# A change to a kernel

A Trainium2 kernel in raw Bass. Each change is traced through the code before it is run; then its result is given, and at the end why.

## The inputs

The reference program's inputs, by name, type and shape:

~~~text
x: float32 [1, 1024, 128]
ctx_1024: float32 [1, 6404, 128]
L0_attn_norm_w: float32 [128]
L0_attn_op_w: float32 [128, 128]
L0_attn_op_b: float32 [128]
L0_attn_f_in_w: float32 [514, 64]
L0_attn_f_conv_w: float32 [384, 4]
L0_attn_f_conv_b: float32 [384]
L0_attn_f_dt_bias: float32 [2]
L0_attn_f_A_log: float32 [2]
L0_attn_f_D: float32 [2]
L0_attn_f_gnorm_w: float32 [128]
L0_attn_f_outp_w: float32 [64, 128]
L0_attn_b_in_w: float32 [514, 64]
L0_attn_b_conv_w: float32 [384, 4]
L0_attn_b_conv_b: float32 [384]
L0_attn_b_dt_bias: float32 [2]
L0_attn_b_A_log: float32 [2]
L0_attn_b_D: float32 [2]
L0_attn_b_gnorm_w: float32 [128]
L0_attn_b_outp_w: float32 [64, 128]
L0_xattn_gamma_media: float32 [128]
L0_xattn_beta_media: float32 [128]
L0_xattn_gamma_lat: float32 [128]
L0_xattn_beta_lat: float32 [128]
L0_xattn_Wq: float32 [128, 1024]
L0_xattn_bq: float32 [1024]
L0_xattn_Wkv: float32 [128, 2048]
L0_xattn_bkv: float32 [2048]
L0_xattn_Wo: float32 [1024, 128]
L0_xattn_bo: float32 [128]
L0_ffn_ln_gamma: float32 [128]
L0_ffn_ln_beta: float32 [128]
L0_ffn_router_w: float32 [128, 8]
L0_ffn_gate_up_w: float32 [8, 128, 1024]
L0_ffn_down_w: float32 [8, 512, 128]
L0_ffn_shared_gate_up_w: float32 [128, 256]
L0_ffn_shared_down_w: float32 [128, 128]
~~~

## The kernel

This version passes the check below. Parts that the changes do not touch are left out, as marked.

~~~python
import numpy as np
from contextlib import ExitStack
import concourse.bass as bass
from concourse import mybir
F32, F16, U32 = mybir.dt.float32, mybir.dt.float16, mybir.dt.uint32
ACT, ALU, AX = mybir.ActivationFunctionType, mybir.AluOpType, mybir.AxisListType
P = 128
D = 128
T = 1024
TC = T // P
CTX = 6404
CC = CTX // P
LEFT = CTX - CC * P
HD = 64
H = 8
E, F, FS = 8, 512, 128
EPS = 1e-5
NCH = 1 + TC + CC
LAT0, CTX0 = 1, 1 + TC
QB = 512
NBLK = H * T // QB
# ... lines 22 to 24 left out
XS, WS, HS = 16.0, 64.0, 4.0
# ... lines 26 to 36 left out
RING = 4
UPS = DOWNS = 3
DOWN0 = 2 + UPS
NPART = 6
HT = TC // 2
# ... lines 42 to 67 stand in the diff
    def __init__(self, i, k):
        self.i, self.k = i, k
def step_number(j, st):
    return NS * j + 6 * st.i + (LOOP0 + st.k) if isinstance(st, Turn) else NS * j + st
def place_of(st):
    return (LOOP0 + st.k, st.i) if isinstance(st, Turn) else (st, 0)
# ... lines 74 to 78 left out
def layer(nc, a, out):
    ctx = ExitStack()
    with ctx:
# ... lines 82 to 84 left out
        def sem(name):
            sems[name] = ctx.enter_context(nc.semaphore(name))
            return sems[name]
        def carve(arena):
            at = [0]
            def take(shape, dt=F32, p=P):
                n = int(np.prod(shape))
                words = n if dt != F16 else (n + 1) // 2
                v = arena[0:p, at[0]:at[0] + words]
                at[0] += words
                assert at[0] <= arena.shape[1], (at[0], arena.shape)
                if dt != F32:
                    v = v.bitcast(dt)
                if len(shape) > 1:
                    names = "abcde"[:len(shape)]
                    v = v.rearrange(f"p ({' '.join(names)}) -> p {' '.join(names)}",
                                    **{k: s for k, s in zip(names, shape)})
                return v
            return take
        PS = ctx.enter_context(nc.psum_tensor("PS", [P, 8, 512], F32))
        z_arena = sb("z_arena", [P, 4 * NCH * P // 2])
        take = carve(z_arena)
        Zhi, Zlo = take([NCH, P], F16), take([NCH, P], F16)
        ZThi, ZTlo = take([NCH * P], F16), take([NCH * P], F16)
        take = carve(z_arena)
# ... lines 110 to 112 left out
        take = carve(z_arena)
        xfT_1 = take([QB])
        xfhi_1, xflo_1 = take([QB], F16), take([QB], F16)
        hhi, hlo = take([2, 4, QB], F16), take([2, 4, QB], F16)
        shi, slo = take([QB], F16), take([QB], F16)
        gcl, sil, hid = take([RING, QB]), take([RING, QB]), take([RING, QB])
        xf_1 = take([HT, D])
        p_arena = sb("p_arena", [P, CC * P])
        take = carve(p_arena)
        ctx_sb = take([CC, P])
        take = carve(p_arena)
# ... lines 124 to 129 stand in the diff
        Wkv, Wo = take([2 * H * D]), take([H, D])
        take = carve(a_arena)
        A = take([4, 4, QB], F16)
        w_arena = sb("w_arena", [P, 15744])
        take = carve(w_arena)
        GUhi, GUlo = take([E, 2 * F], F16), take([E, 2 * F], F16)
        DNhi, DNlo = take([E, 4, D], F16), take([E, 4, D], F16)
# ... lines 137 to 139 left out
        take = carve(w_arena)
# ... lines 141 to 158 left out
        take = carve(ah_arena)
        AHhi, AHlo = take([H, 2, D], F16), take([H, 2, D], F16)
        take = carve(ah_arena)
        xs2 = take([TC, 2, 2, HD])
        VO = sb("VO", [P, H, 2, D + 2])
        wt_arena = sb("wt_arena", [P, 2 * 5 * P])
        take = carve(wt_arena)
# ... lines 166 to 169 left out
        take = carve(wt_arena)
        WT = take([2, 5 * P])
        take = carve(wt_arena)
        xfhi_0, xflo_0 = take([QB], F16), take([QB], F16)
        lg, cb, cb2 = take([2, HT, E]), take([2, HT, E]), take([2, HT, E])
        mx8, ix8, ixf = take([2, HT, 8]), take([2, HT, 8], U32), take([2, HT, 8])
        ex, wts = take([2, HT]), take([2, 2, HT])
        yi, ui = take([2 * HT], U32), take([2 * HT])
        AH32 = sb("AH32", [P, 2, D])
        acc = sb("acc", [P, TC, D])
        m_arena = sb("m_arena", [P, T])
        take = carve(m_arena)
        Bm, Xw = take([2, 2, P]), take([2, 2, P])
        take = carve(m_arena)
        zl = take([TC, D])
        take = carve(m_arena)
        xf_0, xfT_0 = take([HT, D]), take([QB])
        xf, xfT, xfhi, xflo = (xf_0, xf_1), (xfT_0, xfT_1), (xfhi_0, xfhi_1), (xflo_0, xflo_1)
        R0, R00 = sb("R0", [1, 2, QB]), sb("R00", [1, 2, QB])
        I32, J32, ones, Epat = (sb(n, [P, P]) for n in ("I32", "J32", "ones", "Epat"))
        I16, J16 = sb("I16", [P, P], F16), sb("J16", [P, P], F16)
# ... lines 191 to 204 left out
        iota8 = sb("iota8", [P, E])
        rw = sb("rw", [P, E])
        rt = sb("rt", [P, 6, TC])
        V = {n: vecs[:, i:i + 1] for i, n in enumerate(
# ... lines 209 to 214 left out
        consts = sem("consts")
# ... lines 216 to 226 left out
        diag_ready, ss_ps, yo_used = sem("diag_ready"), sem("ss_ps"), sem("yo_used")
# ... lines 228 to 234 left out
        a_ps, a_hi, a_lo, r0_done = sem("a_ps"), sem("a_hi"), sem("a_lo"), sem("r0_done")
        mx_done, mx_read, m_col, m_neg, m_row = sem("mx_done"), sem("mx_read"), sem("m_col"), sem("m_neg"), sem("m_row")
        row_sum, row_hi, row_lo = sem("row_sum"), sem("row_hi"), sem("row_lo")
        qk_done, hi_ready, p32_ready, lo_ready = sem("qk_done"), sem("hi_ready"), sem("p32_ready"), sem("lo_ready")
        pv_done, u_evac, o_ps, o_rd, o_acc = sem("pv_done"), sem("u_evac"), sem("o_ps"), sem("o_rd"), sem("o_acc")
        w_scaled, w_head = sem("w_scaled"), sem("w_head")
# ... lines 241 to 247 stand in the diff
        def heads_of(v):
            return v.rearrange("p (h d) -> p h d", h=2)
        def doubled(v):
            return heads_of(v).unsqueeze(2).to_broadcast([P, 2, 2, HD])
        def bcast_row(v, n):
            return v.rearrange("(o d) -> o d", o=1).to_broadcast([n, v.shape[0]])
# ... lines 254 to 261 left out
        for q, m in enumerate(dirs):
            lo, hi = HD * q, HD * q + HD
# ... lines 264 to 296 left out
        def halves_of(bank, at=0):
# ... lines 298 to 314 left out
        def row_bank(b):
            return 4 if isinstance(b, int) and b == 0 else 6
        def left_columns(zt):
# ... lines 318 to 323 stand in the diff
            for hi, lo in (dst[0:2], dst[2:4]):
                if len(hi.shape) == 3:
                    hi, lo = (x.rearrange("p i d -> p (i d)") for x in (hi, lo))
                for o in range(0, hi.shape[1], piece):
                    w = min(piece, hi.shape[1] - o)
# ... lines 329 to 331 left out
        def _(sp):
# ... lines 333 to 336 left out
            for s_part, part in zip(ld_ctx, ct):
                sp.dma_start(*part).then_inc(s_part, 16)
            loads(sp, ld_mw, mw)
            loads(sp, ld_aw, aw)
            sp.dma_start(Wq, a["Wq"]).then_inc(ld_b, 16)
# ... lines 342 to 347 stand in the diff
            sp.wait_ge(zlT_v, 2)
            sp.wait_ge(z_lo, N_HI + 1)
            for e in range(E + 1):
                if e >= 2:
                    sp.wait_ge(stage_used, NPART * (e - 1))
                b = stage[:, e % 2]
                if e < E:
                    sp.dma_start(b[:, 0:2 * F], a["gate_up_w"][e]).then_inc(ld_st[e % 2], 16)
                    sp.dma_start(b[:, 2 * F:].rearrange("p (i d) -> p i d", i=4),
                                 a["down_w"][e].rearrange("(i p) d -> p i d", p=P)).then_inc(ld_st[e % 2], 16)
# ... lines 358 to 363 stand in the diff
            sp.wait_ge(stored, 16 * TC)
        @block.gpsimd
        def _(pool):
            g = nc.gpsimd
            n = [0]
            def settle(ins):
                n[0] += 1
                ins.then_inc(pool_step, 1)
                pool.wait_ge(pool_step, n[0])
# ... lines 373 to 375 left out
            g.affine_select(out=J32[:], in_=J32[:], compare_op=ALU.not_equal, fill=1.0, base=1 - P,
                            pattern=[[1, P]], channel_multiplier=1)
            settle(g.affine_select(out=I32[:], in_=I32[:], compare_op=ALU.not_equal, fill=1.0, base=0,
                                   pattern=[[-1, P]], channel_multiplier=1))
# ... lines 380 to 465 left out
            for e in range(E + 1):
                pool.wait_ge(ld_st[e % 2], 32 * (e // 2) + 32)
                pairs = (GUhi[:, e], GUlo[:, e], DNhi[:, e], DNlo[:, e]) if e < E else (SGhi, SGlo, SDhi, SDlo)
                for k, (src, hi, lo) in enumerate(stage_parts(e % 2, pairs)):
                    n_piece = NPART * e + k + 1
                    g.tensor_scalar(src, src, WS, 0.0, ALU.mult, ALU.add).then_inc(w_scaled, 1)
                    pool.wait_ge(w_scaled, n_piece)
                    g.tensor_copy(hi, src).then_inc(w_head, 1)
                    pool.wait_ge(w_head, n_piece)
                    g.tensor_tensor(lo, src, hi, ALU.subtract).then_inc(stage_used, 1)
# ... lines 476 to 491 stand in the diff
            def root(k):
# ... lines 493 to 591 left out
            def wide_act(h):
# ... lines 593 to 595 left out
                s.copy(WT[:, h % 2, 0:3 * P], PS[:, W_BANKS(h)[0], 0:3 * P]).then_inc(wt_sb, 1)
                act.wait_ge(wt_ps, 2 * h + 2)
                s.copy(WT[:, h % 2, 3 * P:5 * P], PS[:, W_BANKS(h)[1], 0:2 * P]).then_inc(wt_sb, 1)
            def joint_act(h):
                act.wait_ge(ah_ps, h + 1)
                b = PS[:, W_BANKS(h)[2], :].rearrange("p (k g d) -> p k g d", k=2, g=2)
# ... lines 602 to 607 stand in the diff
            def turned_keys(i, dst, done):
                c0, w = (KV_GROUPS + [(0, 1)])[i]
                bank = high_bank(i) if dst is ZThi else low_bank(i)
                act.wait_ge(zt_ps, (0 if dst is ZThi else N_KEYS) + i + 1)
                if c0:
                    s.copy(dst[:, c0 * P:(c0 + w) * P], PS[:, bank, 0:w * P]).then_inc(done, 1)
# ... lines 614 to 710 left out
            def silu(u, k):
                act.wait_ge(f_clip, u + 1)
                if not (isinstance(u, int) and u < RING):
                    act.wait_ge(f_hid, u + (1 - RING))
                s.activation(sil[:, k % RING], gcl[:, k % RING], ACT.Silu, scale=1 / (XS * WS)).then_inc(f_silu, 1)
            def high(u, k, dst, freed):
# ... lines 717 to 754 stand in the diff
            v = nc.vector
            n = [0]
            def settle(ins):
                n[0] += 1
                ins.then_inc(dve_step, 1)
                dve.wait_ge(dve_step, n[0])
            def inv_root(k, w, var, mul=1.0, add=EPS, twice=False):
                first = v.tensor_scalar(rs[:, 0, 0:w], var, mul, add, ALU.mult, ALU.add)
                if twice:
                    first = v.tensor_scalar(rs[:, 0, w:2 * w], var, 1.0 + EPS, EPS * EPS, ALU.mult, ALU.add)
# ... lines 765 to 914 left out
            for c in range(TC):
# ... lines 916 to 935 left out
                elif c == 4:
                    dve.wait_ge(ld_mw, N_MW)
                    v.scalar_tensor_tensor(out=x_sb, in0=x_sb, scalar=2.0, in1=opb[:].unsqueeze(1).to_broadcast([P, TC, D]),
                                           op0=ALU.mult, op1=ALU.add)
                elif c == 5:
                    dve.wait_ge(ld_aw, N_AW)
                    for g, k in enumerate("ml"):
# ... lines 943 to 948 stand in the diff
            dve.wait_ge(out_evac, TC)
            dve.wait_ge(z_scaled, CC + 1)
            v.memset(zl[:, :, 0:1], ZS)
            dve.wait_ge(ss_ps, 1)
# ... lines 953 to 1075 left out
            def turned_low(half):
                dve.wait_ge(xf_hi, half + 1)
                v.scalar_tensor_tensor(out=xflo[half], in0=xfT[half], scalar=XS, in1=xfhi[half], op0=ALU.mult,
                                       op1=ALU.subtract).then_inc(xf_lo, 1)
            def route(half, piece):
                m, l = mx8[:, half], lg[:, half]
                wide = lambda x: x.unsqueeze(2).to_broadcast([P, HT, E])
                if piece == 0:
                    for t in range(HT):
                        last = v.max(m[:, t], l[:, t])
                    settle(last)
                elif piece == 1:
                    for t in range(HT):
                        last = v.max_index(ix8[:, half, t], m[:, t], l[:, t])
                    settle(last)
                elif piece == 2:
                    v.tensor_copy(ixf[:, half], ix8[:, half])
                    v.tensor_tensor(ex[:, half].unsqueeze(2), m[:, :, 1:2], m[:, :, 0:1], ALU.subtract).then_inc(rt_v, 1)
                elif piece == 3:
                    dve.wait_ge(rt_a, half + 1)
                    settle(v.tensor_scalar(wts[:, half, 0], ex[:, half], 1.0, HS * WS, ALU.add, ALU.mult))
                    settle(v.reciprocal(wts[:, half, 0], wts[:, half, 0]))
                    settle(v.tensor_tensor(wts[:, half, 1], wts[:, half, 0], ex[:, half], ALU.mult))
                elif piece < 6:
                    k, dst = piece - 4, (cb, cb2)[piece - 4][:, half]
                    settle(v.tensor_tensor(dst, iota8[:].unsqueeze(1).to_broadcast([P, HT, E]),
                                           ixf[:, half, :, k:k + 1].to_broadcast([P, HT, E]), ALU.is_equal))
                    settle(v.tensor_tensor(dst, dst, wide(wts[:, half, k]), ALU.mult))
                else:
                    settle(v.tensor_tensor(cb[:, half], cb[:, half], cb2[:, half], ALU.add))
# ... lines 1106 to 1179 left out
            project_acc(NBLK - 1, 0)
            project_acc(NBLK - 1, 1)
            def clip(u, k):
                dve.wait_ge(f_gate, u + 1)
                if not (isinstance(u, int) and u < RING):
# ... lines 1185 to 1282 stand in the diff
                last = v.bn_aggr(mv[:, t, :], st6[:, t, :])
            settle(last)
            inv_root(4, HT, mv[:, 0:HT, 1])
            for t in ALL_TILES:
                norm_row(xf[1][:, t, :], acc[:, HT + t, :], t).then_inc(fin, 1)
        @block.tensor
        def _(pe):
            t = nc.tensor
            def mm(o, l, r, start=True, stop=True):
                return t.matmul(o, l, r, start=start, stop=stop)
# ... lines 1293 to 1679 left out
            def turned_low(i):
                c0, w = (KV_GROUPS + [(0, 1)])[i]
                pe.wait_ge(z_lo, (c0 - CTX0 + w - 1) // HIW + 2 if c0 else 1)
                if i >= 1:
                    pe.wait_ge(zt_lo, i if low_bank(i) == low_bank(i - 1) else i - 1)
                turned_keys(i, Zlo, low_bank(i))
# ... lines 1686 to 1731 left out
            def gate_up(u, k, hi, lo, at, o, half):
                if o == 0 and u >= 2:
                    pe.wait_ge(f_clip, u - 1)
                if o == 1 and u >= UPS:
                    pe.wait_ge(f_hid, u + 1 - UPS)
                xh, xl = xfhi[half], xflo[half]
                bank, c = PS[:, 2 + u % UPS if o else u % 2], slice(at, at + P)
                mm(bank, hi[:, c], xh, stop=False)
                mm(bank, hi[:, c], xl, start=False, stop=False)
                mm(bank, lo[:, c], xh, start=False).then_inc((f_gate, f_up)[o], 1)
            def down(n, ready, hid_hi, hid_lo, his, los):
                pe.wait_ge(f_lo, ready)
                if n >= DOWNS:
                    pe.wait_ge(dn_acc, n + 1 - DOWNS)
                o = PS[:, DOWN0 + n % DOWNS, 0:P]
                for i in range(len(his)):
                    mm(o, hid_hi[i], his[i], start=i == 0, stop=False)
# ... lines 1749 to 1784 stand in the diff
                    pe.wait_ge(xf_lo, 2)
                else:
                    pe.wait_ge(stage_used, NPART * E + 2)
                for o in range(2):
# ... lines 1789 to 1818 stand in the diff
    "L0_xattn_beta_lat": "beta_lat", "L0_xattn_Wq": "Wq", "L0_xattn_bq": "bq", "L0_xattn_Wkv": "Wkv",
# ... lines 1820 to 1824 left out
def kernel(**inputs):
# ... lines 1826 to 1830 left out
    def dram(name):
        x = _np.ascontiguousarray(inputs[name])
        arrays[f"in_{name}"] = x
        return nc.dram_tensor(f"in_{name}", x.shape, mybir.dt.from_np(x.dtype), kind="ExternalInput").ap()
# ... lines 1835 to 1840 left out
~~~

## The check

Each version is built for the chip and then run in the instruction-level simulator with its race detector on. The run must end, and the outputs must be finite and agree with the reference within bounds. A version can fail by a data race, a semaphore race, a deadlock, NaN or inf, wrong values, a read of memory that it has not written, or a refusal by the build. The simulator fills memory that was never written with NaN and refuses most reads of bytes that still belong to an earlier tile. The race detector takes semaphore waits and drains, with what follows from them, as order. Queue order serves between TensorE's matmuls and transposes, except in the row-tile case below; on another engine it does not order a compute instruction's write after an earlier compute instruction's read, whatever the distance. It also counts as data races, when nothing orders them, two engines on one PSUM bank and 32-partition quadrant, reads included; two matmuls from different row tiles of one tiling mode into one bank and quadrant; and two Pool instructions in which different Q7 cores both read or both write the same 16 partitions, the cores being counted from each operand's start partition. A wait on an engine's compute instruction covers its earlier compute instructions. Most reads of SBUF or PSUM bytes last written under another tensor's name are refused, padding included.

## Change 1, to the kernel above

~~~diff
--- before.py
+++ after.py
@@ -42,26 +42,33 @@
 UNITS = 1 + 4 * E
 def unit_of(half, e, i):
     return UNITS * half + 1 + 4 * e + i
-def tile_of(half, e, t):
-    if half:
-        return 42 + 4 * e + t
-    return 4 + 4 * e + t if isinstance(e, int) and e == 0 else 9 + t if isinstance(e, int) and e == 1 else 6 + 4 * e + t
+def tile_of(e, t):
+    if isinstance(e, int) and e < 4:
+        return (4, 9, 14, 19)[e] + t
+    return 25 + 4 * (e - 4) + t
 def shared_tile(half, t):
-    return 38 * half + t
-TURNED, ROUTED = 8, 13
-NTILES = tile_of(1, E - 1, HT - 1) + 1
+    return 41 * half + t
+TURNED, ROUTED, COUNTED, ROWS = 8, 13, 18, (23, 24)
+NTILES = shared_tile(1, HT - 1) + 1
 ALL_TILES = range(HT)
-def tiles_at(half, e, i):
+SLOTS = 15
+ROW = 2 * D + 4
+def tiles_at(e, i):
     plain = {0: ([("own", -2, 2)], [("own", -2, 3)]), 1: ([], []), 2: ([], [("own", -1, 0)]), 3: ([], [("own", -1, 1)])}
-    first = {(0, 0): {0: ([], []), 2: ([("shared", 0, 0)], [("shared", 0, 1)]), 3: ([("shared", 0, 2)], [("shared", 0, 3)])},
-             (0, 1): {0: ([], [])},
-             (0, 2): {1: ([], [("turned", 0, 0)])},
-             (0, 3): {1: ([], [("routed", 0, 0)])},
-             (1, 0): {0: ([], []), 1: ([], [("other", E - 1, 0)]), 2: ([], [("other", E - 1, 1)]),
-                      3: ([("other", E - 1, 2)], [("other", E - 1, 3)])},
-             (1, 1): {0: ([("shared", 0, 0)], [("shared", 0, 1)]), 1: ([("shared", 0, 2)], [("shared", 0, 3)])}}
-    return first.get((half, e) if isinstance(e, int) else None, {}).get(i, plain[i])
+    first = {0: {0: ([], []), 2: ([("shared", 0, 0)], [("shared", 0, 1)]), 3: ([("shared", 0, 2)], [("shared", 0, 3)])},
+             1: {0: ([], [])},
+             2: {1: ([], [("turned", 0, 0)])},
+             3: {1: ([], [("routed", 0, 0)])},
+             4: {1: ([], [("counted", 0, 0)])},
+             5: {1: ([("rows", 0, 0)], [("rows", 1, 0)])}}
+    return first.get(e, {}).get(i, plain[i])
 BEFORE_SHARED = ([("other", E - 2, 2)], [("other", E - 2, 3)])
+BEHIND_SHARED = {0: ([("other", E - 1, 0)], [("other", E - 1, 1)]), 1: ([("other", E - 1, 2)], [("other", E - 1, 3)]),
+                 2: ([("shared", 0, 0), ("shared", 0, 1)], [("shared", 0, 2), ("shared", 0, 3)])}
+def unit_of_slots(i):
+    return UNITS + 1 + i
+def up_bank(u):
+    return 2 + u % UPS if u <= UNITS else 2 + (u + 1) % 2
 def is_latent(chunk):
     return LAT0 <= chunk < CTX0
 class Turn:
@@ -124,6 +131,19 @@
         Phi, Plo = take([3, 2 * QB], F16), take([3, 2 * QB], F16)
         P32 = take([2, 2 * QB])
         U_sb = take([2, QB])
+        take = carve(p_arena)
+        xrow = take([2, HT, ROW], F16)
+        xg_sb = take([SLOTS, ROW], F16)
+        xt, yw = take([3, 2, P], F16), take([3, 2, P], F16)
+        Cs, slot_iota, zrow = take([3, QB], F16), take([QB], F16), take([P], F16)
+        tokid, oh, cnt = take([HT]), take([2, HT, E]), take([HT, E])
+        rk, pf, place_in, pr = take([2, HT, E]), take([HT, E]), take([HT, E]), take([2, HT, E])
+        posf, posu = take([2, HT]), take([2, HT], U32)
+        ntu, ntf, incl, begin = take([E], U32), take([E]), take([E]), take([E])
+        reach, etf, etu = take([SLOTS, E]), take([SLOTS]), take([SLOTS], U32)
+        xrow_f = xrow.rearrange('p k t n -> p (k t n)').bitcast(F32).rearrange('p (k t n) -> p k t n', k=2, t=HT)
+        xg_f = xg_sb.rearrange('p i n -> p (i n)').bitcast(F32).rearrange('p (i n) -> p i n', i=SLOTS)
+        xg_dram = nc.dram_tensor("xg_dram", (SLOTS * P, ROW // 2), F32, kind="Internal").ap()
         a_arena = sb("a_arena", [P, 4 * 4 * QB // 2])
         take = carve(a_arena)
         zs_b = take([TC, P])
@@ -241,7 +261,12 @@
         xf_ready, xfT_ps, xfT_v, xf_hi, xf_lo = sem("xf_ready"), sem("xfT_ps"), sem("xfT_v"), sem("xf_hi"), sem("xf_lo")
         rt_ps, rt_read, rt_v, rt_a = sem("rt_ps"), sem("rt_read"), sem("rt_v"), sem("rt_a")
         f_gate, f_up, f_clip, f_silu, f_hid, f_hi, f_lo = (sem(n) for n in ("f_gate", "f_up", "f_clip", "f_silu", "f_hid", "f_hi", "f_lo"))
-        dn_ps, dn_acc, last_lo = sem("dn_ps"), sem("dn_acc"), sem("last_lo")
+        dn_ps, dn_acc = sem("dn_ps"), sem("dn_acc")
+        xg_zero, strict_ready, slot_consts = sem("xg_zero"), sem("strict_ready"), sem("slot_consts")
+        cnt_ready, et_ready, rows_ready = sem("cnt_ready"), sem("et_ready"), sem("rows_ready")
+        sent = sem("sent")
+        xg_ld = [sem(f"xg_ld{k}") for k in range(3)]
+        xt_ps, xt_sb, c_ready, y_ps, y_hi, y_lo, comb_ps = (sem(n) for n in ("xt_ps", "xt_sb", "c_ready", "y_ps", "y_hi", "y_lo", "comb_ps"))
         acc_ready = sem("acc_ready")
         fin, stored, sq_st = sem("fin"), sem("stored"), sem("sq_st")
         block = ctx.enter_context(nc.Block())
@@ -318,6 +343,10 @@
             return zt[:, 0:96].rearrange("p (g n) -> p g n", n=32)[:, :, 0:LEFT]
         def W_BANKS(h):
             return (4, 5, 6 + h % 2) if h < EARLY else (6, 7, 5)
+        SLOT_PARTS = [range(0, 3), range(3, 9), range(9, SLOTS)]
+        hh_hi, hh_lo = (h.rearrange("p a i n -> p (a i) n") for h in (hhi, hlo))
+        def part_of(i):
+            return [i in r for r in SLOT_PARTS].index(True)
         def stage_parts(par, dst):
             piece = 256
             at = 0
@@ -342,6 +371,9 @@
             sp.dma_start(brow[0:1, :], bcast_row(a["bq"], 1)).then_inc(ld_b, 16)
             sp.dma_start(brow[1:3, :], a["bkv"].rearrange("(r n) -> r n", r=2)).then_inc(ld_b, 16)
             loads(sp, ld_fv, fv)
+            sp.wait_ge(consts, 2)
+            sp.dma_start(xg_dram.rearrange("(p i) n -> p (i n)", p=P),
+                         VO[:].rearrange("p h g n -> p (h g n)")[:, 0:SLOTS * ROW // 2]).then_inc(xg_zero, 16)
             sp.wait_ge(z_lo, 1)
             sp.dma_start(Zhi[32:32 + LEFT, 0, :], Zlo[0:LEFT, 0, :]).then_inc(left_st, 16)
             sp.dma_start(Zhi[64:64 + LEFT, 0, :], Zhi[0:LEFT, 0, :]).then_inc(left_st, 16)
@@ -358,6 +390,10 @@
                 else:
                     sp.dma_start(b[:, 0:2 * FS], a["shared_gate_up_w"]).then_inc(ld_st[e % 2], 16)
                     sp.dma_start(b[:, 2 * FS:2 * FS + D], a["shared_down_w"]).then_inc(ld_st[e % 2], 16)
+            sp.wait_ge(sent, 16 * 2 * HT)
+            for k, r in enumerate(SLOT_PARTS):
+                sp.dma_start(xg_f[:, r.start:r.stop, :],
+                             xg_dram.rearrange("(i p) n -> p i n", p=P)[:, r.start:r.stop, :]).then_inc(xg_ld[k], 16)
             for c in range(TC):
                 sp.wait_ge(fin, c + 1)
                 sp.dma_start(outr[:, c, :], xf[c // HT][:, c % HT, :]).then_inc(stored, 16)
@@ -476,16 +512,34 @@
             def hidden_low(u, k, lo, hi):
                 pool.wait_ge(f_hi, u + 1)
                 g.tensor_tensor(lo, hid[:, k % RING], hi, ALU.subtract).then_inc(f_lo, 1)
-            def expert_low(half, e, par, blocks=4):
-                for i in range(blocks):
-                    hidden_low(unit_of(half, e, i), half + 1 + i, hlo[:, par, i], hhi[:, par, i])
-            for half in range(2):
-                hidden_low(UNITS * half, half, slo, shi)
-                with pool.Fori(0, E // 2 - half) as pair:
-                    for par in range(2):
-                        expert_low(half, 2 * pair + par, par)
-            for e in (E - 2, E - 1):
-                expert_low(1, e, e % 2, 4 if e < E - 1 else 3)
+            pool.wait_ge(ss_ps, 1)
+            g.affine_select(out=J32[:], in_=ones[:], compare_op=ALU.is_gt, fill=0.0, base=0,
+                            pattern=[[1, P]], channel_multiplier=-1).then_inc(strict_ready, 1)
+            pool.wait_ge(o_acc, 2 * NBLK)
+            g.iota(slot_iota, [[1, QB]], base=0, channel_multiplier=0, allow_small_or_imprecise_dtypes=True)
+            g.iota(tokid, [[P, HT]], base=0, channel_multiplier=1, allow_small_or_imprecise_dtypes=True)
+            g.memset(zrow, 0.0).then_inc(slot_consts, 1)
+            def expert_low(e, par, send=()):
+                for i in range(4):
+                    hidden_low(unit_of(0, e, i), 1 + i, hlo[:, par, i], hhi[:, par, i])
+                    if i < len(send):
+                        send_rows(*send[i])
+            def send_rows(k, t):
+                if (k, t) == (0, 0):
+                    pool.wait_ge(rows_ready, 1)
+                    pool.wait_ge(xg_zero, 16)
+                g.indirect_dma_start(xg_dram, bass.IndirectOffsetOnAxis(ap=posu[:, k, t:t + 1], axis=0), xrow_f[:, k, t, :],
+                                     None).then_inc(sent, 16)
+            hidden_low(0, 0, slo, shi)
+            with pool.Fori(0, 3) as pair:
+                for par in range(2):
+                    expert_low(2 * pair + par, par)
+            for e in (6, 7):
+                expert_low(e, e % 2, [(e - 6, t) for t in range(HT)])
+            hidden_low(UNITS, 1, slo, shi)
+            for i in range(SLOTS):
+                u = unit_of_slots(i)
+                hidden_low(u, u, hh_lo[:, i % 8], hh_hi[:, i % 8])
         @block.scalar
         def _(act):
             s = nc.scalar
@@ -602,6 +656,8 @@
                 scale = AHS * AS / ZS * float(D) ** -0.5
                 if h:
                     act.wait_ge(ah_lo, h)
+                else:
+                    act.wait_ge(xg_zero, 16)
                 s.activation(AH32[:], b[:, 0], ACT.Copy, scale=scale).then_inc(ah_f32, 1)
                 s.activation(AHhi[:, h], b[:, 0], ACT.Copy, scale=scale).then_inc(ah_sb, 1)
                 s.copy(VO[:, h, :, 0:D], b[:, 1]).then_inc(ah_sb, 1)
@@ -717,38 +773,52 @@
                 act.wait_ge(f_hid, u + 1)
                 after(act, dn_ps, freed)
                 s.copy(dst, hid[:, k % RING]).then_inc(f_hi, 1)
-            def expert_high(half, e, par, i):
-                static = isinstance(e, int)
-                if static and e < 2:
-                    freed = tile_of(0, E - 2 + e, HT - 1) + 1 if half else 0
-                else:
-                    freed = tile_of(half, e - 2, HT - 1) + 1
-                high(unit_of(half, e, i), half + 1 + i, hhi[:, par, i], freed)
-            def shared_act(half):
-                silu(UNITS * half, half)
-                if half:
-                    expert_high(0, E - 1, 1, 3)
-            def expert_act(half, e, par):
+            def expert_high(e, par, i):
+                freed = 0 if isinstance(e, int) and e < 2 else tile_of(e - 2, HT - 1) + 1
+                high(unit_of(0, e, i), 1 + i, hhi[:, par, i], freed)
+            def expert_act(e, par):
                 for i in range(4):
-                    silu(unit_of(half, e, i), half + 1 + i)
+                    silu(unit_of(0, e, i), 1 + i)
                     if i:
-                        expert_high(half, e, par, i - 1)
-                    elif isinstance(e, int) and e == 0:
-                        high(UNITS * half, half, shi, shared_tile(0, HT - 1) + 1 if half else 0)
+                        expert_high(e, par, i - 1)
+                    elif e == 0:
+                        high(0, 0, shi, 0)
                     else:
-                        expert_high(half, e - 1, 1 - par, 3)
-                    if half == 0 and isinstance(e, int) and (e, i) == (2, 3):
+                        expert_high(e - 1, 1 - par, 3)
+                    if (e, i) == (2, 3):
                         half_act(1, 0)
-                    if half == 0 and isinstance(e, int) and (e, i) == (4, 2):
+                    if (e, i) == (4, 2):
                         half_act(1, 1)
                         s.activation(rt[:, 5, 0:1], iota8[:, 0:1], ACT.Silu)
-            shared_act(0)
+            def slots_turned(i):
+                act.wait_ge(xt_ps, i + 1)
+                if i >= 3:
+                    act.wait_ge(f_up, unit_of_slots(i - 3) + 1)
+                s.copy(xt[:, i % 3], PS[:, 4, 0:2 * P].rearrange("p (k n) -> p k n", k=2)).then_inc(xt_sb, 1)
+            def weighed_high(i):
+                act.wait_ge(y_ps, i + 1)
+                if i >= 3:
+                    act.wait_ge(comb_ps, i - 2)
+                s.activation(yw[:, i % 3, 0], PS[:, 5 + i % 2, 0:P], ACT.Copy,
+                             scale=xg_f[:, i, D + 1:D + 2]).then_inc(y_hi, 1)
+            silu(0, 0)
             for e in range(E):
-                expert_act(0, e, e % 2)
-            shared_act(1)
-            for e in range(E):
-                expert_act(1, e, e % 2)
-            expert_high(1, E - 1, 1, 3)
+                expert_act(e, e % 2)
+            silu(UNITS, 1)
+            expert_high(E - 1, 1, 3)
+            slots_turned(0)
+            high(UNITS, 1, shi, shared_tile(0, HT - 1) + 1)
+            for i in range(SLOTS + 3):
+                if i + 1 < SLOTS:
+                    slots_turned(i + 1)
+                if i < SLOTS:
+                    silu(unit_of_slots(i), unit_of_slots(i))
+                if i >= 3:
+                    weighed_high(i - 3)
+                if i < SLOTS:
+                    if i >= 8:
+                        act.wait_ge(y_ps, i - 7)
+                    high(unit_of_slots(i), unit_of_slots(i), hh_hi[:, i % 8], tile_of(E - 2 + i // 4, HT - 1) + 1 if i < 8 else 0)
             root(4)
         @block.vector
         def _(dve):
@@ -943,6 +1013,7 @@
                         settle(v.tensor_scalar(Tm[:, g], Epat[:], V["g_" + k], None, ALU.mult))
                         v.tensor_copy(Tm[:, g, 0:1], V["b_" + k]).then_inc(t_ready, 1)
                 elif c == 6:
+                    dve.wait_ge(xg_zero, 16)
                     for h in range(H):
                         last = v.tensor_copy(VO[:, h, :, D:D + 1], I32[:, 0:1].unsqueeze(1).to_broadcast([P, 2, 1]))
                     last.then_inc(t_ready, 1)
@@ -1185,98 +1256,162 @@
                     dve.wait_ge(f_silu, u + (1 - RING))
                 lim = 10.0 * XS * WS
                 v.tensor_scalar(gcl[:, k % RING], PS[:, u % 2], lim, -lim, ALU.min, ALU.max).then_inc(f_clip, 1)
-            def hidden(u, k):
+            def hidden(u, k, bank=None):
                 dve.wait_ge(f_silu, u + 1)
                 dve.wait_ge(f_up, u + 1)
                 if not (isinstance(u, int) and u < RING):
                     dve.wait_ge(f_hi, u + (1 - RING))
                     dve.wait_ge(f_lo, u + (1 - RING))
-                v.scalar_tensor_tensor(out=hid[:, k % RING], in0=PS[:, 2 + u % UPS], scalar=HS / (XS * WS),
+                v.scalar_tensor_tensor(out=hid[:, k % RING], in0=PS[:, 2 + u % UPS if bank is None else bank], scalar=HS / (XS * WS),
                                        in1=sil[:, k % RING], op0=ALU.mult, op1=ALU.mult).then_inc(f_hid, 1)
-            def down_acc(n, c, share, bank=None):
+            def down_acc(n, c, share):
                 dve.wait_ge(dn_ps, n + 1)
                 if n >= 2:
                     dve.wait_ge(dn_acc, n - 1)
-                bank = DOWN0 + n % DOWNS if bank is None else bank
-                v.scalar_tensor_tensor(out=acc[:, c, :], in0=PS[:, bank, 0:P], scalar=share,
+                v.scalar_tensor_tensor(out=acc[:, c, :], in0=PS[:, DOWN0 + n % DOWNS, 0:P], scalar=share,
                                        in1=acc[:, c, :], op0=ALU.mult, op1=ALU.add).then_inc(dn_acc, 1)
-            def expert_acc(half, e, t, bank=None):
-                down_acc(tile_of(half, e, t), HT * half + t, cb[:, half, t, e:e + 1], bank)
+            def expert_acc(e, t):
+                down_acc(tile_of(e, t), t, cb[:, 0, t, e:e + 1])
+            def bank_of(n):
+                return PS[:, DOWN0 + n % DOWNS]
+            def tile_read(n):
+                dve.wait_ge(dn_acc, n)
+                v.memset(ui[:, 0:1], 0.0).then_inc(dn_acc, 1)
             def tile_dve(half, e, kind, k, t):
                 if kind == "own":
-                    expert_acc(half, e + k, t)
+                    expert_acc(e + k, t)
                 elif kind == "other":
-                    expert_acc(0, k, t)
+                    expert_acc(k, t)
                 elif kind == "shared":
                     down_acc(shared_tile(half, t), HT * half + t, 1 / (HS * WS))
                 elif kind == "turned":
                     dve.wait_ge(dn_ps, TURNED + 1)
                     turned(1, DOWN0 + TURNED % DOWNS).then_inc(xfT_v, 1)
                     dve.wait_ge(xfT_v, 2)
-                    dve.wait_ge(dn_acc, TURNED)
-                    v.memset(ui[:, 0:1], 0.0).then_inc(dn_acc, 1)
+                    tile_read(TURNED)
+                elif kind == "routed":
+                    dve.wait_ge(dn_ps, ROUTED + 1)
+                    v.tensor_copy(lg[:, 1], bank_of(ROUTED)[:, 0:HT * E].rearrange("p (c e) -> p c e", c=HT)).then_inc(rt_read, 1)
+                    dve.wait_ge(rt_read, 2)
+                    tile_read(ROUTED)
+                elif kind == "counted":
+                    dve.wait_ge(dn_ps, COUNTED + 1)
+                    settle(v.tensor_copy(rk.rearrange("p a t e -> p (a t e)"), bank_of(COUNTED)[:, 0:2 * HT * E]))
+                    tile_read(COUNTED)
                 else:
-                    dve.wait_ge(dn_ps, ROUTED + 1)
-                    v.tensor_copy(lg[:, 1], PS[:, DOWN0 + ROUTED % DOWNS, 0:HT * E].rearrange("p (c e) -> p c e", c=HT)).then_inc(rt_read, 1)
-                    dve.wait_ge(rt_read, 2)
-                    dve.wait_ge(dn_acc, ROUTED)
-                    v.memset(ui[:, 0:1], 0.0).then_inc(dn_acc, 1)
-            def side_work(half, e, i):
+                    dve.wait_ge(dn_ps, ROWS[k] + 1)
+                    settle(v.tensor_copy(xrow[:, :, :, k * D:(k + 1) * D],
+                                         bank_of(ROWS[k]).rearrange("p (t n) -> p t n", t=HT).unsqueeze(1).to_broadcast([P, 2, HT, D])))
+                    tile_read(ROWS[k])
+            def hot(piece):
+                if piece == 0:
+                    for k in range(2):
+                        last = v.tensor_tensor(oh[:, k], iota8[:].unsqueeze(1).to_broadcast([P, HT, E]),
+                                               ixf[:, 1, :, k:k + 1].to_broadcast([P, HT, E]), ALU.is_equal)
+                    settle(last)
+                    v.tensor_tensor(cnt, oh[:, 0], oh[:, 1], ALU.add).then_inc(cnt_ready, 1)
+                elif piece == 1:
+                    settle(v.tensor_copy(pf[:, 0], rk[:, 1, 0]))
+                    for t in range(1, HT):
+                        settle(v.tensor_tensor(pf[:, t], pf[:, t - 1], rk[:, 1, t], ALU.add))
+                elif piece == 2:
+                    settle(v.tensor_scalar(ntu, pf[:, HT - 1], float(P - 1), None, ALU.add))
+                    settle(v.tensor_scalar(ntu, ntu, 7, None, ALU.logical_shift_right))
+                    settle(v.tensor_copy(ntf, ntu))
+                    settle(v.tensor_tensor_scan(incl, ones[:, 0:E], ntf, 0.0, ALU.mult, ALU.add))
+                elif piece == 3:
+                    settle(v.tensor_tensor(begin, incl, ntf, ALU.subtract))
+                    settle(v.tensor_scalar(begin, begin, float(P), None, ALU.mult))
+                    settle(v.tensor_tensor(place_in, rk[:, 0], begin.unsqueeze(1).to_broadcast([P, HT, E]), ALU.add))
+                    settle(v.tensor_tensor(place_in[:, 1:HT], place_in[:, 1:HT], pf[:, 0:HT - 1], ALU.add))
+                elif piece == 4:
+                    settle(v.tensor_tensor(pr, oh, place_in.unsqueeze(1).to_broadcast([P, 2, HT, E]), ALU.mult))
+                    settle(v.tensor_reduce(posf.unsqueeze(3), pr, AX.X, ALU.add))
+                    settle(v.tensor_copy(posu, posf))
+                elif piece == 5:
+                    dve.wait_ge(slot_consts, 1)
+                    v.tensor_copy(xrow_f[:, :, :, D], tokid.unsqueeze(1).to_broadcast([P, 2, HT]))
+                    v.tensor_copy(xrow_f[:, :, :, D + 1], wts[:, 1]).then_inc(rows_ready, 1)
+                else:
+                    settle(v.tensor_tensor(reach[0:1], incl[0:1].unsqueeze(1).to_broadcast([1, SLOTS, E]),
+                                           slot_iota[0:1, 0:SLOTS].unsqueeze(2).to_broadcast([1, SLOTS, E]), ALU.is_le))
+                    settle(v.tensor_reduce(etf[0:1].unsqueeze(2), reach[0:1], AX.X, ALU.add))
+                    v.tensor_scalar(etu[0:1], etf[0:1], float(E - 1), None, ALU.min).then_inc(et_ready, 1)
+            def side_work(e, i):
                 at = 4 * e + i
-                if half == 0:
-                    if at == 0:
-                        dve.wait_ge(o_acc, 2 * NBLK)
-                    if at < 8:
-                        half_norm(1, at)
-                    elif at == 12:
-                        turned_low(1)
-                    elif at in (13, 14):
-                        half_norm(1, at - 5)
-                    elif 15 <= at < 18:
-                        route(1, at - 15)
-                    elif 21 <= at < 25:
-                        route(1, at - 18)
-                elif 5 <= at < 13:
-                    if at == 5:
+                if at == 0:
+                    dve.wait_ge(o_acc, 2 * NBLK)
+                if at < 8:
+                    half_norm(1, at)
+                elif at == 12:
+                    turned_low(1)
+                elif at in (13, 14):
+                    half_norm(1, at - 5)
+                elif at == 15:
+                    route(1, 0)
+                    route(1, 1)
+                elif at == 16:
+                    route(1, 2)
+                    settle(v.memset(ui[:, 0:1], 0.0))
+                    hot(0)
+                elif at in (18, 19, 20):
+                    hot(at - 17)
+                elif at == 21:
+                    hot(4)
+                    route(1, 3)
+                elif at == 22:
+                    hot(5)
+                elif at == 24:
+                    hot(6)
+            def expert_dve(e):
+                for i in range(4):
+                    clip(unit_of(0, e, i), 1 + i)
+                    if i:
+                        tiles, of = tiles_at(e, i - 1), e
+                    elif e == 0:
+                        tiles, of = ([], []), e
+                    else:
+                        tiles, of = tiles_at(e - 1, 3), e - 1
+                    for kind, k, t in sum(tiles, []):
+                        tile_dve(0, of, kind, k, t)
+                    hidden(unit_of(0, e, i) - 1, i)
+                    side_work(e, i)
+            def choice(i):
+                dve.wait_ge(xg_ld[part_of(i)], 16)
+                if i >= 3:
+                    dve.wait_ge(comb_ps, i - 2)
+                v.tensor_scalar(Cs[:, i % 3], slot_iota, xg_f[:, i, D:D + 1], None, ALU.is_equal).then_inc(c_ready, 1)
+            def weighed_low(i):
+                dve.wait_ge(y_hi, i + 1)
+                v.scalar_tensor_tensor(out=yw[:, i % 3, 1], in0=PS[:, 5 + i % 2, 0:P], scalar=xg_f[:, i, D + 1:D + 2],
+                                       in1=yw[:, i % 3, 0], op0=ALU.mult, op1=ALU.subtract).then_inc(y_lo, 1)
+            clip(0, 0)
+            for e in range(E):
+                expert_dve(e)
+            clip(UNITS, 1)
+            hidden(UNITS - 1, UNITS - 1)
+            for kind, k, t in sum(tiles_at(E - 1, 3), []) + sum(BEFORE_SHARED, []):
+                tile_dve(0, E - 1, kind, k, t)
+            hidden(UNITS, UNITS)
+            for i in range(SLOTS):
+                u = unit_of_slots(i)
+                clip(u, u)
+                choice(i)
+                if i >= 3:
+                    weighed_low(i - 3)
+                for kind, k, t in sum(BEHIND_SHARED.get(i, ()), []):
+                    tile_dve(1, E, kind, k, t)
+                hidden(u, u, up_bank(u))
+                if 4 <= i < 12:
+                    if i == 4:
                         dve.wait_ge(dn_acc, shared_tile(1, 0))
-                    half_norm(0, at - 5, twice=False)
-            def shared_dve(half):
-                clip(UNITS * half, half)
-                if half:
-                    hidden(UNITS * half - 1, half + 3)
-                    for kind, k, t in sum(tiles_at(0, E - 1, 3), []):
-                        tile_dve(0, E - 1, kind, k, t)
-            def expert_dve(half, e, par):
-                static = isinstance(e, int)
-                for i in range(4):
-                    clip(unit_of(half, e, i), half + 1 + i)
-                    if i:
-                        tiles, of = tiles_at(half, e, i - 1), (half, e)
-                    elif static and e == 0:
-                        tiles, of = BEFORE_SHARED if half else ([], []), (half, e)
-                    else:
-                        tiles, of = tiles_at(half, e - 1, 3), (half, e - 1)
-                    for kind, k, t in sum(tiles, []):
-                        tile_dve(*of, kind, k, t)
-                    hidden(unit_of(half, e, i) - 1, half + i)
-                    if static:
-                        side_work(half, e, i)
-            shared_dve(0)
-            for e in range(E):
-                expert_dve(0, e, e % 2)
-            shared_dve(1)
-            for e in range(E):
-                expert_dve(1, e, e % 2)
-            hidden(unit_of(1, E - 1, 3), 1 + 1 + 3)
-            for kind, k, t in sum(tiles_at(1, E - 1, 3), []):
-                tile_dve(1, E - 1, kind, k, t)
-            dve.wait_ge(f_hi, unit_of(1, E - 1, 3) + 1)
-            v.tensor_tensor(hlo[:, 1, 3], hid[:, (1 + 1 + 3) % RING], hhi[:, 1, 3], ALU.subtract).then_inc(last_lo, 1)
-            for t in (2, 3):
-                expert_acc(1, E - 2, t)
+                    half_norm(0, i - 4, twice=False)
+            for i in range(SLOTS - 3, SLOTS):
+                weighed_low(i)
+            dve.wait_ge(comb_ps, SLOTS)
+            dve.wait_ge(dn_acc, NTILES)
             for t in ALL_TILES:
-                expert_acc(1, E - 1, t, DOWN0 + tile_of(1, E - 1, 0) % DOWNS if t == 0 else (0, 2, 3)[t - 1])
-                dve.wait_ge(dn_acc, tile_of(1, E - 1, t) + 1)
+                settle(v.tensor_tensor(acc[:, HT + t, :], acc[:, HT + t, :], PS[:, 7, t * P:(t + 1) * P], ALU.add))
                 v.bn_stats(st6[:, t, :], acc[:, HT + t, :]).then_inc(sq_st, 1)
             dve.wait_ge(sq_st, HT)
             for t in ALL_TILES:
@@ -1749,36 +1884,43 @@
                     mm(o, hid_hi[i], los[i], start=False, stop=False)
                     last = mm(o, hid_lo[i], his[i], start=False, stop=i == len(his) - 1)
                 last.then_inc(dn_ps, 1)
-            def last_bank(t):
-                return DOWN0 + tile_of(1, E - 1, 0) % DOWNS if t == 0 else (0, 2, 3)[t - 1]
-            def last_downs(t, blocks):
+            def expert_down(e, par, t):
                 at = slice(t * P, (t + 1) * P)
-                o = PS[:, last_bank(t), 0:P]
-                for i in blocks:
-                    h, l = hhi[:, 1, i, at], hlo[:, 1, i, at]
-                    mm(o, h, DNhi[:, E - 1, i, :], start=i == 0, stop=False)
-                    mm(o, h, DNlo[:, E - 1, i, :], start=False, stop=False)
-                    last = mm(o, l, DNhi[:, E - 1, i, :], start=False, stop=i == 3)
-                return last
-            def expert_down(half, e, par, t):
-                at = slice(t * P, (t + 1) * P)
-                down(tile_of(half, e, t), unit_of(half, e, 3) + 1,
+                down(tile_of(e, t), unit_of(0, e, 3) + 1,
                      [hhi[:, par, i, at] for i in range(4)], [hlo[:, par, i, at] for i in range(4)],
                      [DNhi[:, e, i, :] for i in range(4)], [DNlo[:, e, i, :] for i in range(4)])
-            def tile_pe(half, e, par, kind, k, t):
+            def tile_pe(half, e, kind, k, t):
                 if kind == "own":
-                    expert_down(half, e + k, (par + k) % 2, t)
+                    expert_down(e + k, (e + k) % 2, t)
                 elif kind == "other":
-                    expert_down(0, k, k % 2, t)
+                    expert_down(k, k % 2, t)
                 elif kind == "shared":
                     at = slice(t * P, (t + 1) * P)
                     down(shared_tile(half, t), UNITS * half + 1, [shi[:, at]], [slo[:, at]], [SDhi], [SDlo])
                 elif kind == "turned":
                     pe.wait_ge(dn_acc, TURNED + 1 - DOWNS)
                     half_turned(1, DOWN0 + TURNED % DOWNS).then_inc(dn_ps, 1)
-                else:
+                elif kind == "routed":
                     pe.wait_ge(dn_acc, ROUTED + 1 - DOWNS)
                     half_routed(1, DOWN0 + ROUTED % DOWNS).then_inc(dn_ps, 1)
+                elif kind == "counted":
+                    pe.wait_ge(dn_acc, COUNTED + 1 - DOWNS)
+                    pe.wait_ge(cnt_ready, 1)
+                    pe.wait_ge(strict_ready, 1)
+                    o = PS[:, DOWN0 + COUNTED % DOWNS]
+                    of_all = cnt.rearrange("p t e -> p (t e)")
+                    mm(o[:, 0:HT * E], J32[:], of_all)
+                    mm(o[:, HT * E:2 * HT * E], ones[:], of_all).then_inc(dn_ps, 1)
+                else:
+                    pe.wait_ge(dn_acc, ROWS[k] + 1 - DOWNS)
+                    if k == 0:
+                        pe.wait_ge(xf_hi, 2)
+                        pe.wait_ge(xf_lo, 2)
+                    o = PS[:, DOWN0 + ROWS[k] % DOWNS]
+                    for t_ in range(HT):
+                        at = slice(t_ * P, (t_ + 1) * P)
+                        last = mm(o[:, at], (xfhi, xflo)[k][1][:, at], I16[:])
+                    last.then_inc(dn_ps, 1)
             def shared_pe(half):
                 if half:
                     pe.wait_ge(xf_hi, 2)
@@ -1789,30 +1931,84 @@
                     gate_up(UNITS * half, half, SGhi, SGlo, FS * o, o, half)
                     if half:
                         for kind, k, t_ in BEFORE_SHARED[o]:
-                            tile_pe(0, E, 0, kind, k, t_)
-            def expert_pe(half, e, par):
+                            tile_pe(0, E, kind, k, t_)
+            def expert_pe(e):
                 for i in range(4):
                     for o in range(2):
-                        gate_up(unit_of(half, e, i), half + 1 + i, GUhi[:, e], GUlo[:, e], i * P + F * o, o, half)
-                        for kind, k, t_ in tiles_at(half, e, i)[o]:
-                            tile_pe(half, e, par, kind, k, t_)
+                        gate_up(unit_of(0, e, i), 1 + i, GUhi[:, e], GUlo[:, e], i * P + F * o, o, 0)
+                        for kind, k, t_ in tiles_at(e, i)[o]:
+                            tile_pe(0, e, kind, k, t_)
+            GU_flat = [w.rearrange("p e c -> p (e c)") for w in (GUhi, GUlo)]
+            DN_flat = [w.rearrange("p e i d -> p (e i d)") for w in (DNhi, DNlo)]
+            def turn_slots(i):
+                pe.wait_ge(xg_ld[part_of(i)], 16)
+                if i == 0:
+                    pe.wait_ge(f_hid, UNITS)
+                else:
+                    pe.wait_ge(xt_sb, i)
+                for k in range(2):
+                    last = mm(PS[:, 4, k * P:(k + 1) * P], xg_sb[:, i, k * D:(k + 1) * D], I16[:])
+                last.then_inc(xt_ps, 1)
+            def slots_gate_up(i, o):
+                u = unit_of_slots(i)
+                if o == 0:
+                    pe.wait_ge(xt_sb, i + 1)
+                    pe.wait_ge(f_clip, u - 1)
+                else:
+                    pe.wait_ge(f_hid, u - 2 if i == 0 else u - 1)
+                bank = PS[:, up_bank(u) if o else u % 2]
+                xh, xl = xt[:, i % 3, 0], xt[:, i % 3, 1]
+                for blk in range(4):
+                    hi, lo = (w[:, bass.ds(expert[i] * (2 * F) + (F * o + blk * P), P)] for w in GU_flat)
+                    c = bank[:, blk * P:(blk + 1) * P]
+                    mm(c, hi, xh, stop=False)
+                    mm(c, hi, xl, start=False, stop=False)
+                    last = mm(c, lo, xh, start=False)
+                last.then_inc((f_gate, f_up)[o], 1)
+            def slots_down(i):
+                u = unit_of_slots(i)
+                pe.wait_ge(f_lo, u + 1)
+                if i == 0:
+                    pe.wait_ge(dn_acc, NTILES)
+                elif i >= 2:
+                    pe.wait_ge(y_lo, i - 1)
+                o = PS[:, 5 + i % 2, 0:P]
+                for blk in range(4):
+                    at = slice(blk * P, (blk + 1) * P)
+                    hi, lo = (w[:, bass.ds(expert[i] * (4 * D) + blk * D, D)] for w in DN_flat)
+                    mm(o, hh_hi[:, i % 8, at], hi, start=blk == 0, stop=False)
+                    mm(o, hh_hi[:, i % 8, at], lo, start=False, stop=False)
+                    last = mm(o, hh_lo[:, i % 8, at], hi, start=False, stop=blk == 3)
+                last.then_inc(y_ps, 1)
+            def combine(i):
+                pe.wait_ge(c_ready, i + 1)
+                pe.wait_ge(y_lo, i + 1)
+                if i == 0:
+                    mm(PS[:, 7, :], zrow[0:1, :], slot_iota[0:1, :], stop=False)
+                for t_ in range(HT):
+                    at = slice(t_ * P, (t_ + 1) * P)
+                    for k in range(2):
+                        last = mm(PS[:, 7, at], Cs[:, i % 3, at], yw[:, i % 3, k], start=False, stop=i == SLOTS - 1 and k == 1)
+                last.then_inc(comb_ps, 1)
             shared_pe(0)
             for e in range(E):
-                expert_pe(0, e, e % 2)
+                expert_pe(e)
             shared_pe(1)
-            for e in range(E):
-                expert_pe(1, e, e % 2)
-            for t_ in (2, 3):
-                expert_down(1, E - 2, 0, t_)
-            pe.wait_ge(f_lo, unit_of(1, E - 1, 2) + 1)
-            pe.wait_ge(f_clip, unit_of(1, E - 1, 2) + 1)
-            pe.wait_ge(f_hid, unit_of(1, E - 1, 2) + 1)
-            pe.wait_ge(dn_acc, tile_of(1, E - 1, 0) + 1 - DOWNS)
-            for t_ in range(HT):
-                last_downs(t_, range(3))
-            pe.wait_ge(last_lo, 1)
-            for t_ in range(HT):
-                last_downs(t_, range(3, 4)).then_inc(dn_ps, 1)
+            pe.wait_ge(et_ready, 1)
+            expert = [t.value_load(etu[0:1, i:i + 1], min_val=0, max_val=E - 1) for i in range(SLOTS)]
+            turn_slots(0)
+            for i in range(SLOTS + 3):
+                if i + 1 < SLOTS:
+                    turn_slots(i + 1)
+                for o in range(2):
+                    if i < SLOTS:
+                        slots_gate_up(i, o)
+                    for kind, k, t_ in BEHIND_SHARED.get(i, ((), ()))[o]:
+                        tile_pe(1, E, kind, k, t_)
+                if 2 <= i < SLOTS + 2:
+                    slots_down(i - 2)
+                if i >= 3:
+                    combine(i - 3)
 _NAMES = {
     "x": "x", "ctx_1024": "ctx", "L0_attn_norm_w": "norm_w", "L0_attn_op_w": "op_w", "L0_attn_op_b": "op_b",
     "L0_xattn_gamma_media": "gamma_media", "L0_xattn_beta_media": "beta_media", "L0_xattn_gamma_lat": "gamma_lat",
~~~

### Trace

**Step 1. Hunks in order.**
- Constants: `tile_of(e, t)`, `shared_tile` with 41, `COUNTED`, `ROWS`, `SLOTS = 15`, `ROW = 260`, `BEHIND_SHARED`, `unit_of_slots`, `up_bank`.
- `p_arena`: a third carve (`xrow`, `xg_sb`, `xt`, `yw`, `Cs`, `slot_iota`, counters) and the DRAM tensor `xg_dram`.
- Semaphores: `last_lo` goes. `xg_zero`, `strict_ready`, `slot_consts`, `cnt_ready`, `et_ready`, `rows_ready`, `sent`, `xg_ld`, `xt_ps`, `xt_sb`, `c_ready`, `y_ps`, `y_hi`, `y_lo` and `comb_ps` come.
- SP: zeroes `xg_dram` from `VO`, later loads `xg_f` in three parts.
- Pool: rebuilds `J32`, iotas, indirect row sends, slot lows.
- ACT: `xg_zero` wait, `slots_turned`, `weighed_high`, slot highs.
- DVE: `xg_zero` wait at `c == 6`, `hot`, `choice`, `weighed_low`, new tail.
- PE: counted and rows tiles, `turn_slots`, `slots_gate_up`, `slots_down`, `combine` on banks 4, 0/1, 2/3, 5/6, 7.

**Step 2. Space.** Does the new carve fit `p_arena`, which has 50*128 = 6400 words? `xrow` 1040, `xg_sb` 1950, `xt` and `yw` 768, `Cs` 768, `slot_iota` 256, `zrow` 64, and the small ones about 490 make about 5336. The gap of 1064 words is 4256 bytes. Small ones in full: 4+64+32+64+32+32+64 = 292, less nothing; 8+8+8+8+8+8 = 48; 120+15+15 = 150; together 490. The total is 5336, so `take`'s assert holds. The zeroing source needs 15*130 = 1950 words and `VO` has 8*2*130 = 2080.

**Step 3. Tile numbers.** Does the PE issue match them? Shared 0..3 run at e=0. At e=1, i=2 and 3 give expert 0 tiles 4 and 5. e=2 gives 6, 7, turned 8, then 9, 10. e=3 gives 11, 12, routed 13, 14, 15. e=4 gives 16, 17, counted 18, 19, 20. e=5 gives 21, 22, rows 23, 24, 25, 26. e=7 ends with 34, and `BEFORE_SHARED` gives 35, 36. `BEHIND_SHARED` gives 37 to 40, then 41 to 44. `NTILES` is 45. DVE walks `tiles_at` one unit behind, in the same order.

**Step 4. Routing.** Are the places right? `J32[p, i]` is 1 for i > p, so the first matmul gives an exclusive rank and `ones` gives the totals. `pf` accumulates over t, `ntu` is (n+127)>>7, and `begin` is the exclusive sum times 128. With 1024 picks over 8 experts at most 8+7 = 15 slots are needed. Empty rows carry weight 0. Whether some reader of `J32` comes after `ss_ps` 1 stands in left-out lines.

`hot(0)` at unit (4,0) increments `cnt_ready` before PE needs it at (4,1). The rows tiles are copied in DVE's pass at (5,2), ahead of `hot(5)` and its `rows_ready`. Pool waits on that at (6,0), and `xg_zero` 16 precedes the sends. SP waits for all 128 of `sent` before its loads.

**Step 5. PSUM banks at the hand-over.** Bank 4's last user is unit 32 (32 % 3 = 2). `turn_slots(0)` waits `f_hid` 33, which covers it. Slot 0 is u=34: gate bank 0, `f_clip` 33 covers unit 32. Up bank 3, last used by unit 31, is covered by `f_hid` 32. Slot 1's up bank 2 was unit 33's, covered by `f_hid` 34. Banks 5 and 7 are free after `dn_acc` 45, which `slots_down(0)` waits for.

**Step 6. Hidden ring.** Slot 0 writes `hh_hi[:, 0]` after `dn_ps` 37, the end of expert 6's tiles. Slot 4 waits for 41, the end of expert 7's. Slot 8 waits `y_ps` 1. Pool's low follows `f_hi`, so it inherits these waits.

**Step 7. Slot pipeline, first trips.** Does every queue get through slots 0 to 2?
- PE i=0: `turn_slots(1)` on `xt_sb` 1, gate and up of slot 0, tiles 37, 38.
- DVE slot 0: `clip(34)`, `choice(0)`, tiles 37, 38, `hidden(34)`. `choice(0)` has no `comb_ps` wait.
- PE i=1: `f_hid` 34 came from `hidden(UNITS, UNITS)`. Tile 40 waits `dn_acc` 38, met in DVE slot 0.
- PE i=2: tiles 41 to 44. Tile 44 waits `dn_acc` 42, and DVE slot 2 accumulates 41 before `hidden(36)`. Then `slots_down(0)` waits `f_lo` 35 and `dn_acc` 45, both reachable, and gives `y_ps` 1.

These three trips go through.

**Step 8. Slot 3 on DVE.** What does each side wait for now? The DVE loop for i=3 issues
`clip(u, u)`, then `choice(i)`, then `if i >= 3: weighed_low(i - 3)`.
`choice(3)` holds `if i >= 3: dve.wait_ge(comb_ps, i - 2)`, that is `comb_ps` >= 1. Only `last.then_inc(comb_ps, 1)` in `combine` raises it, and the first raise is `combine(0)`.

`combine(0)` opens with `pe.wait_ge(c_ready, i + 1)` (met: `c_ready` is 3) and `pe.wait_ge(y_lo, i + 1)`, that is `y_lo` >= 1. `y_lo` is raised only in `weighed_low`, and the first call is `weighed_low(0)`. That call stands on the DVE queue behind `choice(3)`.

Could another path break the ring? `weighed_low` has no earlier call; the trailing `for i in range(SLOTS - 3, SLOTS)` is later still. ACT does reach `weighed_high(0)` in its trip i=3 after `silu(37)`, since `clip(37)` was issued, and sets `y_hi` 1. That feeds only `weighed_low(0)`, which is not issued. The Trainium skill's VectorE page states strict FIFO for the queue, so `weighed_low(0)` cannot pass the blocked wait. DVE waits on PE's `combine(0)`, and PE's `combine(0)` waits on DVE's `weighed_low(0)`. No data value alters this.

**Step 9. Does anything stop PE before that?** PE i=3: `turn_slots(4)` on `xt_sb` 4, supplied by ACT at i=2; `slots_gate_up(3, 0)` on `f_clip` 36; `slots_gate_up(3, 1)` on `f_hid` 36; `slots_down(1)` on `f_lo` 36. All are met, so PE arrives at `combine(0)` and halts there. ACT then halts in `high(37)` on `f_hid` 38, Pool on `f_hi` 38, and SP on a later `fin`.

**Step 10. The remaining places, briefly.** `value_load` of 15 slot experts follows `et_ready`. Whether the PE registers suffice for them is not visible. `combine` seeds bank 7 with a zero product and then adds without start, which sets the bits over the whole bank. `ui` memsets are ordered by `dn_acc` waits and `settle`.

**Step 11. Weighing.** The ring between `choice(3)` and `combine(0)` is certain on every schedule, inside fully printed code. An earlier build refusal over registers or a late reader of `J32` is only possible. The forecast is that the run stops with DVE on `comb_ps` and PE on `y_lo`.

Verdict before the run: it deadlocks (chance of passing: 3 in 100).

### Result

The version deadlocked.

~~~text
DeadlockException: Deadlock detected!
simulate(): machine quiescent with 37 timeline(s) still parked — deadlock:
  core 0 I-10234: parked on SemWait { wait: SyncWait { sync_type: semaphore, id: 241, ant_name: Some("y_lo"), wait_mode: sem_ge_imm, wait_value: Some(1), wait_reg: None }, receive_overhead_ns: 29 }
  core 0 I-136: parked on SemWait { wait: SyncWait { sync_type: semaphore, id: 244, ant_name: Some("fin"), wait_mode: sem_ge_imm, wait_value: Some(1), wait_reg: None }, receive_overhead_ns: 0 }
  core 0 I-1903: parked on SemWait { wait: SyncWait { sync_type: semaphore, id: 221, ant_name: Some("f_hid"), wait_mode: sem_ge_imm, wait_value: Some(38), wait_reg: None }, receive_overhead_ns: 4 }
[cut]
~~~

## Trying a fix

Step 8 found it: `y_lo` with value 1, on I-10234, is PE in `combine(0)`. The `f_hid` 38 line is ACT in `high(37)`, the `fin` 1 line SP. DVE's line is cut. `weighed_low(i - 3)` must precede `choice(i)`; swapping them keeps the three-deep `Cs` reuse guard.

~~~diff
--- before.py
+++ after.py
@@ -1397,7 +1397,7 @@
                 u = unit_of_slots(i)
                 clip(u, u)
-                choice(i)
                 if i >= 3:
                     weighed_low(i - 3)
+                choice(i)
                 for kind, k, t in sum(BEHIND_SHARED.get(i, ()), []):
                     tile_dve(1, E, kind, k, t)
~~~

`weighed_low(0)` needs only `y_hi` 1, which ACT supplies after `y_ps` 1. It gives `y_lo` 1, so `combine(0)` can raise `comb_ps` for `choice(3)`. The same order holds through slot 14, and the trailing three lows match the last combines. No buffer or count changes. The remaining risk is a fault behind the deadlock, in the final values or in left-out readers. Chance of passing: 79 in 100.

The patched version stopped with an error in the simulator.

~~~text
RuntimeError: I-12602: start=False matmul into PS outside an open accumulation group in that PSUM bank (none started, already stopped, or the data belongs to another group): missing start=True?
~~~

### A second try, on top of the first

The first fault is gone and another one that it hid now shows. In `combine`, the seed over `PS[:, 7, :]` opens one group for the whole bank and every later matmul joins with `start=False`. At slot 14, `stop=i == SLOTS - 1 and k == 1` is already true at `t_` 0, the second of eight matmuls. The group ends there, so the next, for `t_` 1, finds it already stopped. I-12602 is likely that one: it lies 2368 instructions past I-10234 of `combine(0)`, far beyond one combine. The change's line stops four times what it starts once. The repair must put the stop only on the last matmul, `t_ == HT - 1`. A `start=True` per quarter instead would clear the bank's written bits. The other new groups pair each start with one stop.

~~~diff
--- before.py
+++ after.py
@@ -1989,5 +1989,6 @@
                     at = slice(t_ * P, (t_ + 1) * P)
                     for k in range(2):
-                        last = mm(PS[:, 7, at], Cs[:, i % 3, at], yw[:, i % 3, k], start=False, stop=i == SLOTS - 1 and k == 1)
+                        last = mm(PS[:, 7, at], Cs[:, i % 3, at], yw[:, i % 3, k], start=False,
+                                  stop=i == SLOTS - 1 and t_ == HT - 1 and k == 1)
                 last.then_inc(comb_ps, 1)
             shared_pe(0)
~~~

The group now stays open through all eight matmuls of slot 14 and ends once, before `comb_ps` 15 lets DVE read bank 7. No operand, wait or count changes. A risk is that the simulator wants the stop over every column the seed opened, though its message speaks of the bank. Otherwise the DVE tail and the final values are untried, and their waits look complete. Chance of passing: 85 in 100.

The patched version passed the check.

The pass confirms that the swap removes the ring and that one stop after the last quarter suffices in the simulator; it was not run on a chip. The swap cures the deadlock. The stop edit mends the group's end in the program, though on trn2 the flag has no observable effect, so there this edit only quiets the check. That I-12602 is the third of slot 14's matmuls, the first for `t_` 1, stays an inference. Given up: `choice(i)` may no longer run ahead of `weighed_low(i - 3)`. The printed code shows no other place to mend.

## Why change 1 failed

Two rules decide the case. The first is in-order issue on the Vector queue, a fact of the Trainium skill's PSUM page, applied to the code's waits: a wait that blocks `choice(3)` also holds back `weighed_low(0)`. A chip would hang too. Before the change neither call existed, so no wait in that loop looked forward to its own queue.

The second is the simulator's: of this kernel's matmuls, one with `start=False` needs an open accumulation group in its PSUM bank, and one stop closes the group that the seed opened over all 512 columns. The old down tiles kept to it, with one start and one stop to each tile, the stop on its last matmul. On trn2 this second fault would be harmless by the Trainium skill's PSUM page, which reports that setting `last_mm` has no observable effect and that the written bits stay set until the next `first_mm`. The remaining quarters of slot 14 would still add there.

The trace in hindsight. Step 8 decided it, with the right pair, slot and semaphore values; step 9 foretold PE on `y_lo` 1 and ACT on `f_hid` 38, both in the message. The tile numbers, the 5336 words and the bank hand-over recount correctly. Step 8 names the wrong page for its FIFO fact, which is a statement of the skill's PSUM and TensorE pages. Step 10 looked at how `combine` starts bank 7 but not at how it stops, and so passed over the fault that the deadlock hid. Its register doubt and the `J32` reader of step 4 rest on an unseen limit and on left-out lines. The patched version keeps both parts, so its pass shows that neither fails this check; it settles nothing about the chip.

To carry over. When a software pipeline gains a buffer-reuse wait, trace the first trip where it is live, and check that no producer its releasing instruction needs is issued later on the waiting engine's own queue. Then trace the last trip too: where the simulator checks a `start=False` matmul for an open accumulation group, a group opened once over a bank, as in `combine`, must not be stopped before its last matmul.
